# A change to a kernel

A Trainium2 kernel in raw Bass. Each change is traced through the code before it is run; then its result is given, and at the end why.

## The inputs

From the reference program:

~~~python
kernel_name = 'mk_recurrent_d2_jaxref_r8_0e49ab'
~~~

The reference program's inputs, by name, type and shape:

~~~text
L0_attn_x: float32 [4, 1024, 128]
L0_attn_w_attn: float32 [384, 128]
L0_attn_w_proj: float32 [128, 128]
L0_ffn_weight: float32 [128, 128]
L0_ffn_alpha: float32 [1]
L0_ffn_bias: float32 [128]
L1_attn_W_in: float32 [384, 128]
L1_attn_W_out: float32 [128, 128]
L1_ffn_router_w: float32 [8, 128]
L1_ffn_router_b: float32 [8]
L1_ffn_w1: float32 [8, 512, 128]
L1_ffn_b1: float32 [8, 512]
L1_ffn_w2: float32 [8, 128, 512]
L1_ffn_b2: float32 [8, 128]
L1_ffn_ln_w: float32 [128]
L1_ffn_ln_b: float32 [128]
~~~

## The kernel

This version passes the check below. Parts that the changes do not touch are left out, as marked.

~~~python
from contextlib import ExitStack
import concourse.bass as bass
import numpy as np
from concourse import mybir
F32 = mybir.dt.float32
F16 = mybir.dt.float16
BF16 = mybir.dt.bfloat16
ALU = mybir.AluOpType
ACT = mybir.ActivationFunctionType
AX = mybir.AxisListType
P = 128
B, T, C = 4, 1024, 128
NT = B * T // P
TAUS = T // P
H, D = 16, 8
W = 64
NG = 4
NPAIR = H // 2
VW = 32
EPS0 = 1e-5
IL = 4
NEG = -1e30
ORD = 5
SW = C + H
E, FF = 8, 512
FB = FF // P
CHEB1, CHEB2 = 7, 8
_ALPHA = np.arange(1, ORD + 2, dtype=np.float32) ** -1.5
_BETA = np.cumsum(_ALPHA[::-1])[::-1][1:].astype(np.float32)
BETA = [float(v) for v in _BETA / _BETA.sum()]
INV = float(D) ** -0.5
CLIP = 1.0 - 1e-6
R1, R2, R3, R4, R5 = (b ** 0.5 for b in BETA)
C3, C4, C5 = 4 * R3 / R1, 8 * R4, 16 * R5 / R1
SQUARED = (C3 ** 0.5) / R1
PARTS = [(0, 0), (1, 0), (0, 1)]
SLOT = 512
BLK = SLOT // P
PASSES = (2 * B * T - E) // SLOT + E
LEAD = 8
GATE = 5
assert LEAD + PASSES < NT
TCOLS = E * E + E + PASSES
class Tile:
    def __init__(self, t, m):
        self.static = isinstance(t, int)
        if self.static:
            t, m = (4 * t + m) // 4, (4 * t + m) % 4
        self.t, self.m = t, m
        self.batch = m % 4
        self.tau = t + m // 4
        self.index = t * 4 + m
        self.exists = not self.static or 0 <= self.index < NT
        self.first = self.static and self.tau == 0
    def before(self, lag):
        return Tile(self.t, self.m - lag)
    def count(self, per, k):
        return self.t * (4 * per) + (self.m * per + k)
class Stage:
    def __init__(self, sem, per=1):
        self.sem, self.per = sem, per
    def wait(self, engine, tile, k=None):
        if tile.static and tile.index < 0:
            return
        k = self.per if k is None else k
        if tile.static and tile.index >= NT:
            tile, k = Tile(TAUS - 1, 3), self.per
        engine.wait_ge(self.sem, tile.count(self.per, k))
def pipeline(engine, step, lags):
    for n in range(8):
        step(Tile(0, n))
    with engine.Fori(2, TAUS) as t:
        for k in range(4):
            step(Tile(t, k))
    for n in range(lags):
        step(Tile(TAUS, n))
def keys_steps(c):
    return CHEB1 * c - min(c, B)
def after(engine, sem, value):
    if value > 0:
        engine.wait_ge(sem, value)
def turn(engine, sem):
    engine.sem_inc(sem, 1)
def program(nc, x, proj_w, ffn_w, alpha, bias0, out_w, rope, eye, win_max, win_exp, pair_sel,
            router_w, router_b, cheb_w, cheb_out_w, tri, descend, earlier, slot_tab, experts_w, b1, b2, ln_w, ln_b, out):
    ctx = ExitStack()
    with ctx:
        def sb(name, shape, dt=F32):
            return ctx.enter_context(nc.sbuf_tensor(name, shape, dt))
        def bank(name, shape, dt=F32):
            return ctx.enter_context(nc.psum_tensor(name, shape, dt))
        def sem(name):
            return ctx.enter_context(nc.semaphore(name))
        def stage(name, per=1):
            return Stage(sem(name), per)
        x_all = sb("x_all", [P, NT, C])
        xn1_all = sb("xn1_all", [P, NT, C])
# ... lines 98 to 111 left out
        half_sb = sb("half_sb", [P, 1])
        early = sb("early", [P, 24 * P])
        early1 = sb("early1", [P, 5 * ORD * SW])
        kt = early1[:, 13 * P:25 * P].bitcast(F16).rearrange("p (b g t) -> p b g t", b=4, g=NG)
        xn, xnt, xn1, xn1t = (early[:, 4 * P * i:4 * P * i + 4 * P].rearrange("p (b c) -> p b c", b=4) for i in range(4))
        pair_sb = early[:, 16 * P:20 * P].bitcast(BF16).rearrange("p (i c) -> p i c", i=NPAIR)
        mm_sb = early[:, 20 * P:24 * P].bitcast(BF16).rearrange("p (b c) -> p b c", b=4)
        wp = early1[:, 0:4 * C]
        wraw, wneg = early1[:, 4 * C:5 * C], early1[:, 5 * C:6 * C]
# ... lines 121 to 157 left out
        rn = sb("rn", [P, 3, E])
        owner_f = sb("owner_f", [1, PASSES, E])
        owner = sb("owner", [1, PASSES], mybir.dt.int32)
        slots = sb("slots", [P, 2, NT], mybir.dt.int32)
        x16 = sb("x16", [P, NT, 2 * C], F16)
# ... lines 163 to 171 left out
        shift = sb("shift", [P, 3])
        kv = sb("kv", [P, 2, ORD * SW])
        pr = sb("pr", [P, ORD, SW])
        nd, oc, oct_ = yts[:, 0:SW], yn, ynt
        dn = sb("dn", [P, 2, H])
        stats2 = sb("stats2", [P, B, 6])
        mv2 = sb("mv2", [P, 2, B, 2])
        rstd2 = sb("rstd2", [P, 2, 2, B])
        eps2_sb = sb("eps2_sb", [P, B])
        m_ps = [bank(f"m_ps{i}", [P, NG, P]) for i in range(2)]
        e_ps = [bank(f"e_ps{i}", [P, 2, 2 * P]) for i in range(2)]
        p_ps = bank("p_ps", [P, 4 * C])
        q_ps = bank("q_ps", [P, 2 * NG, P], F16)
        t_ps = bank("t_ps", [P, 4, P])
        y_ps = bank("y_ps", [P, 4, P])
        tb_ps = t_ps[:, :, :].rearrange("p a b -> p (a b)").bitcast(BF16)
        carry = early[0:1, 0:B * ORD * SW].rearrange("p (b w) -> p b w", b=B)
        last_sb = early[:, 0:2 * ORD * SW].rearrange("p (b w) -> p b w", b=2)
        y2, e2, res0, acc0 = (xs[:, i, :, :, :].rearrange("p h s d -> p (h s d)").bitcast(F32).rearrange("p (b c) -> p b c", b=B)
                              for i in range(4))
        cheb = early1[:, :].rearrange("p (m j w) -> p j m w", m=5, j=ORD)
        xin, xg16 = (xs[:, 2 * i:2 * i + 2, :, :, :].rearrange("p b h s d -> p (b h s d)") for i in range(2))
        xin = xin.rearrange("p (i k c) -> p i k c", i=2, k=BLK)
        xg16 = xg16.rearrange("p (i s t) -> p i s t", i=2, s=2)
        ysb = rt[:, 0:4, :, :].rearrange("p k n e -> p (k n e)").rearrange("p (i k c) -> p i k c", i=2, k=BLK)
        s1_all = xn1t_all
        hid = [pexp[:, :, :, :].rearrange("p j a b -> p (j a b)"),
               vd[:, :, :, :, :].rearrange("p a b i w -> p (a b i w)")[:, 0:FB * B * P]]
        hid = [a.bitcast(F16).rearrange("p (s f t) -> p s f t", s=2, f=FB) for a in hid]
        gel = [rot[:, i, :, :].rearrange("p a b -> p (a b)") for i in range(2)] + \
              [qt[:, 2 * i:2 * i + 2, :, :].rearrange("p b g t -> p (b g t)").bitcast(F32) for i in range(2)]
        w16 = experts_sb[:, :, :].bitcast(F16).rearrange("p k (s c) -> p k s c", s=2)
        res1, acc1 = (gel[i].rearrange("p (b c) -> p b c", b=B) for i in range(2))
# ... lines 205 to 207 left out
        d_ps = [e_ps[i][:, :, :].rearrange("p a (h b) -> p (a h) b", b=P) for i in range(2)]
        cc_ps = [y_ps[:, :, :].rearrange("p a b -> p (a b)"), q_ps[:, :, :].rearrange("p a b -> p (a b)").bitcast(F32)]
        o_ps = p_ps[:, 3 * C:4 * C]
        xt_ps = t_ps[:, :, :].rearrange("p a b -> p (a b)").bitcast(F16)
        pos_ps = d_ps[0].rearrange("p b c -> p (b c)")
        xbuf = nc.dram_tensor("xbuf", (PASSES * SLOT, 2 * C), F16, kind="Internal").ap()
        ybuf = nc.dram_tensor("ybuf", (PASSES * SLOT, C), F32, kind="Internal").ap()
        s_carry = [sem(f"s_carry{b}") for b in range(B)]
        s_out = [sem(f"s_out{i}") for i in range(2)]
        s_late_weights = sem("s_late_weights")
# ... lines 218 to 291 left out
        s_y_copied = sem("s_y_copied")
        s_carry_copied = sem("s_carry_copied")
        s_oc_copied = sem("s_oc_copied")
        s_s1_copied = sem("s_s1_copied")
        s_cw_copied = sem("s_cw_copied")
        s_tanh = sem("s_tanh")
        s_keys = sem("s_keys")
        s_outs = sem("s_outs")
        s_biased = sem("s_biased")
# ... lines 301 to 309 left out
        def _(sp):
            xv = x.rearrange("b (t p) c -> p t b c", p=P)
            xo = x_all[:, :, :].rearrange("p (t b) c -> p t b c", b=B)
            weights = [(wp[:, 0:3 * C], proj_w), (wraw[:, :], ffn_w), (alpha_sb[:, :], alpha), (bias0_sb[:, :], bias0),
                       (wo[:, :], out_w), (rope_sb[:, :, :], rope), (eye_sb[:, :], eye), (rw[:, :], router_w),
                       (rb[:, :], router_b)]
            sp.dma_start(xo[:, 0, :, :], xv[:, 0, :, :]).then_inc(s_x[0], 16)
            for dst, src in weights:
                sp.dma_start(dst, src).then_inc(s_weights, 16)
            sp.dma_start(xo[:, 1, :, :], xv[:, 1, :, :]).then_inc(s_x[1], 16)
            for t in range(2, TAUS):
                sp.dma_start(xo[:, t, :, :], xv[:, t, :, :]).then_inc(s_x[2], 16)
            for dst, src in [(w_in[:, :], cheb_w), (w_out[:, :], cheb_out_w), (tri_sb[:, :], tri), (desc_sb[:, :], descend), (tab_sb[:, :], slot_tab),
                             (b1_sb[:, :, :], b1), (b2_sb[:, :], b2),
                             (lnw_sb[:, :], ln_w), (lnb_sb[:, :], ln_b)]:
                sp.dma_start(dst, src).then_inc(s_late_weights, 16)
            for e in range(E):
                k = slice(2 * FB * e, 2 * FB * e + 2 * FB)
                sp.dma_start(experts_sb[:, k, :], experts_w[:, k, :]).then_inc(s_experts, 16)
            sp.wait_ge(s_cleared, 1)
            for i in range(PASSES):
                sp.dma_start(xbuf[SLOT * i:SLOT * i + SLOT, :].rearrange("(k p) c -> p k c", p=P), zero_sb[:, :].unsqueeze(1).to_broadcast([P, BLK, 2 * C])).then_inc(s_zeroed, 16)
            def load_up(i):
                after(sp, s_gelu, 2 * FB * (i - 1))
                expert = sp.value_load(owner[0:1, i:i + 1], min_val=0, max_val=E - 1)
                sp.dma_start(wb1[:, i % 2, :, :, :], w16[:, bass.ds(expert * (2 * FB), FB), :, :]).then_inc(s_up_in[i % 2], 16)
                sp.dma_start(b1b[:, i % 2, :].unsqueeze(1), b1_sb[:, bass.ds(expert, 1), :]).then_inc(s_up_in[i % 2], 16)
            def load_down(i):
                after(sp, s_pass_done, i - 1)
                expert = sp.value_load(owner[0:1, i:i + 1], min_val=0, max_val=E - 1)
                sp.dma_start(wb2[:, i % 2, :, :, :], w16[:, bass.ds(expert * (2 * FB) + FB, FB), :, :]).then_inc(s_down_in[i % 2], 16)
            def load_rows(i):
                after(sp, s_rows_transposed, i - 1)
                sp.dma_start(xin[:, i % 2, :, :], xbuf[SLOT * i:SLOT * i + SLOT, :].rearrange("(k p) c -> p k c", p=P)).then_inc(s_rows_in[i % 2], 16)
            def carry_row(c):
                sp.wait_ge(s_carry_copied, c + 1)
                sp.dma_start(carry[0:1, c % B, :], last_sb[P - 1:P, c % 2, :]).then_inc(s_carry[c % B], 16)
            def store(i):
                sp.wait_ge(s_y_copied, i + 1)
                sp.dma_start(ybuf[SLOT * i:SLOT * i + SLOT, :].rearrange("(k p) c -> p k c", p=P), ysb[:, i % 2, :, :]).then_inc(s_rows_out[i % 2], 16)
            for c in range(LEAD - 1):
                carry_row(c)
            weights_split.wait(sp, Tile(TAUS - 1, 3))
            sp.wait_ge(s_owner, 1)
            for i in range(2):
                load_up(i)
                load_down(i)
            sp.wait_ge(s_scattered, 16 * 2 * NT)
            load_rows(0)
            load_rows(1)
            for c in range(LEAD - 1, NT):
                i = c - LEAD
                if -1 <= i < PASSES - 3:
                    load_rows(i + 3)
                if 0 <= i < PASSES - 2:
                    load_up(i + 2)
                if 0 < i <= PASSES:
                    store(i - 1)
                if c < NT - B:
                    carry_row(c)
                if 0 <= i < PASSES - 2:
                    load_down(i + 2)
            for n in range(TAUS):
                sp.wait_ge(s_result, n + 1)
                sp.dma_start(out.rearrange("b (t p) c -> p t b c", p=P)[:, n, :, :], res[n % 2]).then_inc(s_out[n % 2], 16)
            sp.wait_ge(s_out[0], 16 * TAUS // 2)
            sp.wait_ge(s_out[1], 16 * TAUS // 2)
        @block.gpsimd
        def _(pool):
            pool.dma_start(eye16_sb[:, :], eye).then_inc(s_masks, 16)
            pool.dma_start(eyeb_sb[:, :], eye).then_inc(s_masks, 16)
            pool.dma_start(winm_sb[:, :, :], win_max).then_inc(s_masks, 16)
            pool.dma_start(pair_sb[:, :, :], pair_sel).then_inc(s_masks, 16)
            pool.dma_start(early_sb[:, :], earlier).then_inc(s_masks, 16)
            for b in range(4):
                pool.dma_start(mm_sb[0:W, b, :], win_exp).then_inc(s_masks, 16)
            def step(head):
                n, l3, l4 = (head.before(i) for i in (1, 4, 6))
                if l4.exists:
                    xn1_ready.wait(pool, l4)
                    turn(pool, s_turn_pool)
                    nc.gpsimd.tensor_copy(xn1_all[:, l4.index, :].rearrange("p (a b) -> p a b", b=IL), xn1[:, l4.batch, :].rearrange("p (b a) -> p a b", b=IL)).then_inc(xn1_stored.sem, 1)
                    turn(pool, s_turn_pool)
                    nc.gpsimd.tensor_copy(x16[:, l4.index, 0:C].rearrange("p (a b) -> p a b", b=IL), xn1[:, l4.batch, :].rearrange("p (b a) -> p a b", b=IL)).then_inc(xn1_stored.sem, 1)
                    xn1_stored.wait(pool, l4, 2)
                    turn(pool, s_turn_pool)
                    nc.gpsimd.tensor_tensor(x16[:, l4.index, C:2 * C], xn1_all[:, l4.index, :], x16[:, l4.index, 0:C], ALU.subtract).then_inc(xn1_stored.sem, 1)
                    xn1t_copied.wait(pool, l4)
                    turn(pool, s_turn_pool)
                    nc.gpsimd.tensor_copy(xn1t_all[:, l4.index, :], xn1t[:, l4.batch, :]).then_inc(xn1_stored.sem, 1)
                if n.exists:
                    weighted.wait(pool, n.before(4))
                    values_placed.wait(pool, n.before(4))
                    turn(pool, s_turn_pool)
                    nc.gpsimd.tensor_copy(vd[:, n.batch, 0, :, :], vd[:, n.batch, 2, :, :]).then_inc(values_kept.sem, 1)
                    high_ready.wait(pool, n)
                    qk_transposed.wait(pool, n.before(4))
                    turn(pool, s_turn_pool)
                    nc.gpsimd.tensor_copy(xs[:, n.batch, 0:H, 2, :], xs[:, n.batch, 0:H, 0, :]).then_inc(parts_doubled.sem, 1)
                    turn(pool, s_turn_pool)
                    nc.gpsimd.tensor_copy(xs[:, n.batch, H:2 * H, 1, :], xs[:, n.batch, H:2 * H, 0, :]).then_inc(parts_doubled.sem, 1)
                if head.exists:
                    stats_ready.wait(pool, head)
                    turn(pool, s_turn_pool)
                    nc.gpsimd.tensor_scalar(rstd[:, head.batch, 0:1], mv[:, head.batch, 1:2], EPS0, None, ALU.add).then_inc(rstd_ready.sem, 1)
                    rstd_ready.wait(pool, head, 1)
                    nc.gpsimd.tensor_tensor(rstd[:, head.batch, 1:2], rstd[:, head.batch, 0:1], half_sb[:, 0:1], ALU.pow).then_inc(rstd_ready.sem, 1)
                if l3.exists:
                    if l3.static and l3.index == 0:
                        pool.wait_ge(s_experts, 16 * E)
                    blocks = bass.ds(l3.index * 2, 2)
                    weights_split.wait(pool, l3.before(1))
                    turn(pool, s_turn_pool)
                    nc.gpsimd.tensor_copy(split_sb[:, :, 0, :], experts_sb[:, blocks, :]).then_inc(weights_split.sem, 1)
                    weights_split.wait(pool, l3, 1)
                    turn(pool, s_turn_pool)
                    nc.gpsimd.tensor_tensor(split_sb[:, :, 1, :], experts_sb[:, blocks, :], split_sb[:, :, 0, :], ALU.subtract).then_inc(weights_split.sem, 1)
                    weights_split.wait(pool, l3, 2)
                    turn(pool, s_turn_pool)
                    nc.gpsimd.tensor_copy(w16[:, blocks, :, :], split_sb[:, :, :, :]).then_inc(weights_split.sem, 1)
                    gate_steps.wait(pool, l3, 8)
                    turn(pool, s_turn_pool)
                    nc.gpsimd.tensor_scalar(rstd1[:, l3.batch, 0:1], mv1[:, l3.batch, 1:2], 1.0 / C, EPS0, ALU.mult, ALU.add).then_inc(rstd1_ready.sem, 1)
                    rstd1_ready.wait(pool, l3, 1)
                    nc.gpsimd.tensor_tensor(rstd1[:, l3.batch, 1:2], rstd1[:, l3.batch, 0:1], half_sb[:, 0:1], ALU.pow).then_inc(rstd1_ready.sem, 1)
            pipeline(pool, step, 6)
            def scatter(n):
                for k in range(2):
                    nc.gpsimd.indirect_dma_start(xbuf, bass.IndirectOffsetOnAxis(ap=slots[:, k, n:n + 1], axis=0), x16[:, n, :], None).then_inc(s_scattered, 16)
            def low_parts(i):
                for f in range(FB):
                    pool.wait_ge(s_gelu, 2 * (FB * i + f) + 2)
                    after(pool, s_pass_done, i - 1)
                    nc.gpsimd.tensor_tensor(hid[i % 2][:, 1, f, :], gel[f], hid[i % 2][:, 0, f, :], ALU.subtract).then_inc(s_low, 1)
            def gather(n):
                for b in range(B):
                    for k in range(2):
                        nc.gpsimd.indirect_dma_start(yg[:, 2 * (B * n + b) + k, :], None, ybuf,
                                                     bass.IndirectOffsetOnAxis(ap=slots[:, k, B * n + b:B * n + b + 1], axis=0)).then_inc(s_gathered[n], 16)
            def deviation(n):
                pool.wait_ge(s_spread, B * (n + 1))
                nc.gpsimd.tensor_tensor(rstd2[:, n % 2, 0, :], mv2[:, n % 2, :, 1], eps2_sb[:, :], ALU.add).then_inc(s_rstd2, 1)
                pool.wait_ge(s_rstd2, 2 * n + 1)
                nc.gpsimd.tensor_tensor(rstd2[:, n % 2, 1, :], rstd2[:, n % 2, 0, :], half_sb[:, 0:1].to_broadcast([P, B]), ALU.pow).then_inc(s_rstd2, 1)
            pool.wait_ge(xn1_stored.sem, 4 * NT)
            pool.wait_ge(s_zeroed, 16 * PASSES)
            pool.wait_ge(s_slots, 1)
            for n in range(NT):
                scatter(n)
            for i in range(PASSES):
                low_parts(i)
            pool.wait_ge(s_rows_out[0], 16 * ((PASSES + 1) // 2))
            pool.wait_ge(s_rows_out[1], 16 * (PASSES // 2))
            gather(0)
            gather(1)
            for n in range(TAUS):
                deviation(n)
                if n + 2 < TAUS:
                    gather(n + 2)
        @block.scalar
        def _(act):
            def step(head):
                n, l2, l3, l4 = (head.before(i) for i in (1, 3, 4, 6))
                def exponentials(j):
                    scored.wait(act, l2, j + 1)
                    weighted.wait(act, l2.before(1), j + 1)
                    nc.scalar.activation(pexp[:, j, :, :], e_ps[j % 2][:, :, :], ACT.Exp,
                                         scale=float(D) ** -0.5).then_inc(exp_ready.sem, 1)
                if l3.exists:
                    gate_in_ready.wait(act, l3)
                    gate_steps.wait(act, l3.before(1), 1)
                    nc.scalar.activation(ez[:, :], z[:, l3.batch, :], ACT.Tanh, scale=0.5).then_inc(gate_exp_ready.sem, 1)
                if l2.exists:
                    exponentials(0)
                xn_transposed.wait(act, n)
                if l4.exists:
                    xn1_transposed.wait(act, l4)
                    routed.wait(act, l4.before(2))
                    xn1_stored.wait(act, l4.before(2))
                    nc.scalar.copy(xn1t[:, l4.batch, :], t_ps[:, 0, :]).then_inc(xn1t_copied.sem, 1)
                if n.exists:
                    projected.wait(act, n.before(4))
                    nc.scalar.copy(xnt[:, n.batch, :], t_ps[:, 1, :]).then_inc(xnt_copied.sem, 1)
                if l2.exists:
                    exponentials(1)
                if n.exists:
                    gate_in_ready.wait(act, n)
                    values_kept.wait(act, n)
                    for blk in range(2):
                        for a in range(2):
                            src = p_ps[W * blk:W * blk + W, 2 * C:3 * C].rearrange("p (i a d) -> p i a d", a=2, d=D)
                            nc.scalar.copy(vd[W * a:W * a + W, n.batch, 1 + blk, :, 9 * a:9 * a + D],
                                           src[:, :, a, :]).then_inc(values_placed.sem, 1)
                    rotated.wait(act, n, 4)
                    qk_transposed.wait(act, n.before(4))
                    parts_doubled.wait(act, n.before(4))
                    nc.scalar.copy(xs[:, n.batch, :, 0, :],
                                   rot[:, n.batch % 2, 0, :].rearrange("p (h d) -> p h d", d=D)).then_inc(high_ready.sem, 1)
                if l2.exists:
                    exponentials(2)
                if l3.exists:
                    yn_transposed.wait(act, l3)
                    out_projected.wait(act, l3.before(1))
                    nc.scalar.copy(ynt[:, :], t_ps[:, 3, :]).then_inc(ynt_copied.sem, 1)
                if l2.exists:
                    exponentials(3)
                if n.exists:
                    scored.wait(act, n.before(4))
                    qk_copied.wait(act, n.before(4))
                    nc.scalar.copy(kt[:, n.batch, :, 0:W], kt[:, n.batch, :, P:W + P]).then_inc(qk_copied.sem, 1) if not n.first else \
                        nc.scalar.copy(kt[:, n.batch, :, 0:W], kt[:, n.batch, :, 0:W]).then_inc(qk_copied.sem, 1)
                    qk_transposed.wait(act, n)
                    nc.scalar.copy(qt[:, n.batch, :, :], q_ps[:, 0:NG, :]).then_inc(qk_copied.sem, 1)
                    qk_copied.wait(act, n, 1)
                    nc.scalar.copy(kt[:, n.batch, :, W:W + P], q_ps[:, NG:2 * NG, :]).then_inc(qk_copied.sem, 1)
                if l2.exists:
                    weighted.wait(act, l2)
                    y_transposed.wait(act, l2.before(1))
                    nc.scalar.copy(yts[:, :], y_ps[:, 0:2, :].rearrange("p a b -> p (a b)")).then_inc(yt_copied.sem, 1)
            act.wait_ge(s_cleared, 1)
            nc.scalar.activation(ez[:, 0:1], ones_sb[:, 0:1], ACT.Exp)
# ... lines 531 to 539 left out
            def v_copy(c):
                act.wait_ge(s_projected2, c + 1)
                after(act, s_keys, keys_steps(c - 1) if c > 1 else 0)
                nc.scalar.copy(vs[:, c % 2, :], p_ps[:, 2 * C:3 * C]).then_inc(s_v_copied, 1)
            def polynomials(c):
                t = cheb[:, :, c % 3:4 + c % 2:3 + c % 2 - c % 3, :]
                act.wait_ge(s_clipped, c + 1)
                after(act, s_keys, keys_steps(c - 1) + 3 if c else 0)
                nc.scalar.activation(poly[:, 0, :, :], t[:, 0, :, 0:C], ACT.Square, scale=SQUARED).then_inc(s_squares, 1)
                act.wait_ge(s_squares, c + 1)
                nc.scalar.activation(poly[:, 1, :, :], poly[:, 0, :, :], ACT.Square, scale=C5 ** 0.5 / C3, bias=shift[:, 1:2])
                nc.scalar.activation(poly[:, 2, :, :], poly[:, 0, :, :], ACT.Square, scale=C4 ** 0.5 / C3, bias=shift[:, 2:3])
                nc.scalar.activation(t[:, 1, :, 0:C], poly[:, 0, :, :], ACT.Identity, scale=2 * R2 / C3, bias=shift[:, 0:1]).then_inc(s_poly, 1)
            def last_copy(c):
                if not 0 <= c < NT - B:
                    return
                act.wait_ge(s_outs, CHEB2 * c + 2)
                if c >= 2:
                    act.wait_ge(s_carry[(c - 2) % B], 16 * ((c - 2) // B + 1))
                nc.scalar.copy(last_sb[96:P, c % 2, 0:3 * SW], cc_ps[0][96:P, 0:3 * SW])
                nc.scalar.copy(last_sb[96:P, c % 2, 3 * SW:5 * SW], cc_ps[1][96:P, 0:2 * SW]).then_inc(s_carry_copied, 1)
            def oc_copy(c):
                act.wait_ge(s_oc_transposed, c + 1)
                after(act, s_projected_out, c)
                nc.scalar.copy(oct_[:, :], o_ps).then_inc(s_oc_copied, 1)
            def s1_copy(c):
                act.wait_ge(s_projected_out, c + 1)
                nc.scalar.mul(s1_all[:, c, :], o_ps, 0.5).then_inc(s_s1_copied, 1)
            def gelus(i, f):
                if not 0 <= i < PASSES:
                    return
                g = FB * i + f
                act.wait_ge(s_hidden, g + 1)
                after(act, s_low, g - FB + 1)
                if f == 0:
                    act.wait_ge(s_up_in[i % 2], 32 * (i // 2 + 1))
                nc.scalar.activation(gel[f], u_ps[f % 2], ACT.Gelu, bias=b1b[:, i % 2, f:f + 1]).then_inc(s_gelu, 1)
                after(act, s_pass_done, i - 1)
                nc.scalar.activation(hid[i % 2][:, 0, f, :], u_ps[f % 2], ACT.Gelu, bias=b1b[:, i % 2, f:f + 1]).then_inc(s_gelu, 1)
            def rows_copy(i):
                if not 0 <= i < PASSES:
                    return
                act.wait_ge(s_rows_transposed, i + 1)
                after(act, s_hidden, FB * (i - 1))
                nc.scalar.copy(xg16[:, i % 2, :, :].rearrange("p s t -> p (s t)"), xt_ps).then_inc(s_rows_copied, 1)
            def y_copy(i):
                if not 0 <= i < PASSES:
                    return
                act.wait_ge(s_pass_done, i + 1)
                after(act, s_rows_out[i % 2], 16 * (i // 2))
                nc.scalar.copy(ysb[:, i % 2, :, :], d_ps[i % 2]).then_inc(s_y_copied, 1)
            v_copy(0)
            v_copy(1)
            polynomials(0)
            polynomials(1)
            for c in range(NT):
                i = c - LEAD
                last_copy(c - 1)
                if c:
# ... lines 599 to 616 left out
            def cw_copy(n):
                act.wait_ge(s_cw_transposed, n + 1)
                after(act, s_bias_summed, n - 1)
                nc.scalar.copy(cwt[:, n % 2, :, :], m_ps[n % 2][0:E, :, :]).then_inc(s_cw_copied, 1)
            cw_copy(0)
            cw_copy(1)
# ... lines 623 to 628 left out
        def _(pe):
# ... lines 630 to 634 left out
            def window(n, j):
                c = j // 2
                ps = m_ps[j % 2]
                maxima_ready.wait(pe, n.before(1), 3 + j) if j < 2 else maxima_ready.wait(pe, n, j - 1)
                nc.tensor.matmul(ps[:, :, :], eyeb_sb[:, :], winm_sb[:, :, :], start=True, stop=True)
                if n.first and c == 0:
                    nc.tensor.matmul(ps[:, :, 0:W], eyeb_sb[:, :], hide_sb[:, :, :], start=False, stop=True, skip_group_check=True)
# ... lines 642 to 654 left out
            def offsets(n, j):
                jp, gg = j // 2, j % 2
                ps = e_ps[j % 2]
                maxima_placed.wait(pe, n)
                exp_ready.wait(pe, n.before(1), 3 + j) if j < 2 else exp_ready.wait(pe, n, j - 1)
                for i in range(2):
                    nc.tensor.matmul(ps[:, i, :], pair_sb[:, jp * NG + 2 * gg + i, :], mm_sb[:, n.batch, :],
                                     start=i == 0, stop=True, skip_group_check=True)
                    if n.first:
                        nc.tensor.matmul(ps[:, i, P:P + W], eyeb_sb[:, :], hide_sb[:, 0, :], start=False, stop=True, skip_group_check=True)
# ... lines 665 to 697 left out
            def step(head):
# ... lines 699 to 748 left out
                if n.exists:
# ... lines 750 to 752 left out
                    qk_copied.wait(pe, l1)
                    if n.static and n.index == 0:
                        pe.wait_ge(s_masks, 16 * 9)
                    for i in range(2 * NG):
# ... lines 757 to 782 left out
            def count():
                pe.wait_ge(s_route_steps, 12 + 1)
                pe.wait_ge(s_masks, 16 * 9)
                columns = ms[:, :, :].rearrange("p n e -> p (n e)")
                nc.tensor.matmul(pos_ps[:, 0:(NT + 1) * E], early_sb[:, :], columns, start=True, stop=False)
                for k in range(1, NT + 1):
                    last = nc.tensor.matmul(pos_ps[:, k * E:(NT + 1) * E], onesb_sb[:, :], columns[:, 0:(NT + 1 - k) * E],
                                            start=False, stop=k == NT)
                last.then_inc(s_counted, 1)
            def project(c):
                after(pe, s_v_copied, c)
                after(pe, s_clipped, c)
                after(pe, s_s1_copied, c - 2)
                nc.tensor.matmul(p_ps[:, 0:3 * C], xn1t_all[:, c, :], w_in[:, :], start=True, stop=True).then_inc(s_projected2, 1)
            def sums(c):
                pe.wait_ge(s_keys, keys_steps(c + 1))
                after(pe, s_outs, CHEB2 * (c - 1) + 2 if c else 0)
                after(pe, s_carry_copied, min(c, NT - B))
                nc.tensor.matmul(cc_ps[0][:, 0:3 * SW], tri_sb[:, :], kv[:, c % 2, 0:3 * SW], start=True, stop=True)
                nc.tensor.matmul(cc_ps[1][:, 0:2 * SW], tri_sb[:, :], kv[:, c % 2, 3 * SW:5 * SW], start=True, stop=True).then_inc(s_summed, 1)
            def transpose_out(c):
                pe.wait_ge(s_outs, CHEB2 * (c + 1))
                pe.wait_ge(s_v_copied, min(c + 3, NT))
                pe.wait_ge(s_clipped, min(c + 3, NT))
                after(pe, s_s1_copied, c)
                nc.tensor.transpose(o_ps, oc[:, :], eye_sb[:, :]).then_inc(s_oc_transposed, 1)
            def project_out(c):
                pe.wait_ge(s_oc_copied, c + 1)
                nc.tensor.matmul(o_ps, oct_[:, :], w_out[:, :], start=True, stop=True).then_inc(s_projected_out, 1)
            def transpose_rows(i):
                if not 0 <= i < PASSES:
                    return
                pe.wait_ge(s_rows_in[i % 2], 16 * (i // 2 + 1))
                after(pe, s_rows_copied, i)
                for part in range(2):
                    for k in range(BLK):
                        at = part * SLOT + k * P
                        last = nc.tensor.transpose(xt_ps[:, at:at + P], xin[:, i % 2, k, part * C:part * C + C], eye16_sb[:, :])
                last.then_inc(s_rows_transposed, 1)
            def up(i, f):
                if not 0 <= i < PASSES:
                    return
                g = FB * i + f
                after(pe, s_gelu, 2 * (g - 1))
                pe.wait_ge(s_rows_copied, i + 1)
                pe.wait_ge(s_up_in[i % 2], 32 * (i // 2 + 1))
                for k, (a, b) in enumerate(PARTS):
                    last = nc.tensor.matmul(u_ps[f % 2], wb1[:, i % 2, f, a, :], xg16[:, i % 2, b, :], start=k == 0, stop=k == len(PARTS) - 1)
                last.then_inc(s_hidden, 1)
            def down(i, b):
                if not 0 <= i < PASSES:
                    return
                pe.wait_ge(s_low, FB * (i + 1))
                pe.wait_ge(s_down_in[i % 2], 16 * (i // 2 + 1))
                after(pe, s_y_copied, i - 1)
                for f in range(FB):
                    for k, (w, x) in enumerate(PARTS):
                        last = nc.tensor.matmul(d_ps[i % 2][:, b, :], hid[i % 2][:, x, f, b * P:b * P + P], wb2[:, i % 2, f, w, :],
                                                start=f == 0 and k == 0, stop=f == FB - 1 and k == len(PARTS) - 1)
                if b == BLK - 1:
                    last.then_inc(s_pass_done, 1)
# ... lines 844 to 850 left out
            for c in range(NT):
                i = c - LEAD
                if i == -1:
                    pe.wait_ge(s_slots, 1)
# ... lines 855 to 862 left out
                down(i, 1)
                sums(c)
                if c + 2 < NT:
                    project(c + 2)
# ... lines 867 to 874 left out
            def bias_terms(n):
                after(pe, s_cw_copied, n - 1)
                for b in range(B):
                    last = nc.tensor.transpose(m_ps[n % 2][0:E, b, :], cw[:, B * n + b, :], eye_sb[:, :])
                last.then_inc(s_cw_transposed, 1)
                pe.wait_ge(s_cw_copied, n + 1)
                after(pe, s_biased, n - 1)
                for b in range(B):
                    last = nc.tensor.matmul(d_ps[n % 2][:, b, :], cwt[:, n % 2, b, :], b2_sb[:, :], start=True, stop=True)
                last.then_inc(s_bias_summed, 1)
            pe.wait_ge(s_gelu, 2 * FB * PASSES)
            pe.wait_ge(s_y_copied, PASSES)
            for n in range(TAUS):
                bias_terms(n)
        @block.vector
        def _(dve):
# ... lines 891 to 905 left out
            dve.wait_ge(s_weights, 16 * 9)
            nc.vector.tensor_reduce(wsum[:, 0:1], wraw[:, :], AX.X, ALU.add, apply_absolute_value=True).then_inc(s_ternary_steps, 1)
            dve.wait_ge(s_abs_summed, 1)
            nc.vector.tensor_scalar(wsum[:, 1:2], t_ps[:, 0, 0:1], 1.0 / (C * C), 0.7, ALU.mult, ALU.mult).then_inc(s_ternary_steps, 1)
# ... lines 910 to 915 left out
            def maxima(n, j):
                max_scored.wait(dve, n, j + 1)
                max_transposed.wait(dve, n.before(4))
                nc.vector.tensor_reduce(mneg[:, n.batch, j // 2, (j % 2) * NG:(j % 2) * NG + NG], m_ps[j % 2][:, :, :],
                                        AX.X, ALU.max, negate=True).then_inc(maxima_ready.sem, 1)
            def step(head):
                n, l1, l3, l4 = (head.before(i) for i in (1, 2, 4, 6))
# ... lines 923 to 1002 left out
                if l3.exists:
# ... lines 1004 to 1012 left out
                    gate_steps.wait(dve, l3, 7)
                    nc.vector.tensor_reduce(mv1[:, l3.batch, 1:2], sg[:, :], AX.X, ALU.add).then_inc(gate_steps.sem, 1)
            for n in range(8):
                step(Tile(0, n))
# ... lines 1017 to 1023 left out
            def link(ins):
                route[0] += 1
                ins.then_inc(s_route_steps, 1)
                dve.wait_ge(s_route_steps, route[0])
            def wide(ap):
                return ap.unsqueeze(2).to_broadcast([P, NT, E])
            logits_ready.wait(dve, Tile(TAUS, 0))
            dve.wait_ge(s_late_weights, 16 * 9)
            steps = tab_sb[:, 0:E].unsqueeze(1).to_broadcast([P, E, E])
            lower = tab_sb[:, E:E + E * E].rearrange("p (a b) -> p a b", b=E)
            passes = tab_sb[0:1, E + E * E:TCOLS].unsqueeze(2).to_broadcast([1, PASSES, E])
            left = logits[:, :, :]
            for k in range(2):
                link(nc.vector.tensor_reduce(rs[:, 2 * k, :], left, AX.X, ALU.max))
                link(nc.vector.tensor_tensor(rt[:, 0, :, :], left, wide(rs[:, 2 * k, :]), ALU.is_equal))
                link(nc.vector.tensor_tensor(rt[:, 1, :, :], rt[:, 0, :, :], desc_sb[:, :].unsqueeze(1).to_broadcast([P, NT, E]), ALU.mult))
                link(nc.vector.tensor_reduce(rs[:, 1, :], rt[:, 1, :, :], AX.X, ALU.max))
                link(nc.vector.tensor_tensor(rt[:, 2 + k, :, :], rt[:, 1, :, :], wide(rs[:, 1, :]), ALU.is_equal))
                if k == 0:
# ... lines 1043 to 1051 left out
            link(nc.vector.tensor_tensor(cells, totals, steps, ALU.is_gt))
            link(nc.vector.tensor_reduce(rn[:, 0, :], cells, AX.X, ALU.add))
            link(nc.vector.tensor_tensor(cells, rn[:, 0, :].unsqueeze(1).to_broadcast([P, E, E]), lower, ALU.mult))
            link(nc.vector.tensor_reduce(rn[:, 1, :], cells, AX.X, ALU.add))
            link(nc.vector.tensor_scalar(rn[:, 2, :], rn[:, 1, :], float(SLOT), None, ALU.mult))
            link(nc.vector.tensor_tensor(rt[:, 0, :, :], pos_ps[:, 0:NT * E].rearrange("p (n e) -> p n e", e=E),
                                         rn[:, 2, :].unsqueeze(1).to_broadcast([P, NT, E]), ALU.add))
            for k in range(2):
                link(nc.vector.tensor_tensor(rt[:, 1, :, :], rt[:, 0, :, :], rt[:, 2 + k, :, :], ALU.mult))
                link(nc.vector.tensor_reduce(rs[:, k, :], rt[:, 1, :, :], AX.X, ALU.add))
            nc.vector.tensor_copy(slots[:, :, :], rs[:, 0:2, :]).then_inc(s_slots, 1)
            link(nc.vector.tensor_tensor(rn[:, 2, :], rn[:, 1, :], rn[:, 0, :], ALU.add))
            link(nc.vector.tensor_tensor(owner_f[:, :, :], rn[0:1, 2, :].unsqueeze(1).to_broadcast([1, PASSES, E]), passes, ALU.is_le))
            link(nc.vector.tensor_reduce(rk[0:1, 0:PASSES], owner_f[:, :, :], AX.X, ALU.add))
            nc.vector.tensor_scalar(owner[:, :], rk[0:1, 0:PASSES], float(E - 1), None, ALU.min).then_inc(s_owner, 1)
            def weights_of_two():
                dve.wait_ge(s_route_exp, 1)
                link(nc.vector.tensor_scalar(rs[:, 6, :], rs[:, 5, :], 1.0, None, ALU.add))
                link(nc.vector.reciprocal(rs[:, 7, :], rs[:, 6, :]))
                link(nc.vector.tensor_tensor(rs[:, 6, :], rs[:, 5, :], rs[:, 7, :], ALU.mult))
                link(nc.vector.tensor_tensor(rt[:, 2, :, :], rt[:, 2, :, :], wide(rs[:, 7, :]), ALU.mult))
                link(nc.vector.tensor_tensor(rt[:, 3, :, :], rt[:, 3, :, :], wide(rs[:, 6, :]), ALU.mult))
                link(nc.vector.tensor_tensor(cw[:, :, :], rt[:, 2, :, :], rt[:, 3, :, :], ALU.add))
                link(nc.vector.memset(eps2_sb[:, :], 1e-12))
            def clip(c):
                dve.wait_ge(s_v_copied, c + 1)
                t = cheb[:, :, c % 3:4 + c % 2:3 + c % 2 - c % 3, :]
                nc.vector.tensor_scalar(t[:, 0, :, 0:C], p_ps[:, 0:2 * C].rearrange("p (a c) -> p a c", a=2), R1 * CLIP, -R1 * CLIP,
                                        ALU.min, ALU.max).then_inc(s_clipped, 1)
            def cheb_keys(c):
                at = [keys_steps(c)]
                def done(ins, wait=True):
                    at[0] += 1
                    ins.then_inc(s_keys, 1)
                    if wait:
                        dve.wait_ge(s_keys, at[0])
                dve.wait_ge(s_poly, c + 1)
                t = cheb[:, :, c % 3:4 + c % 2:3 + c % 2 - c % 3, :]
                sums = kv[:, c % 2, :].rearrange("p (j w) -> p j w", w=SW)
                done(nc.vector.tensor_scalar(t[:, 3, :, 0:C], poly[:, 2, :, :], -R4, None, ALU.add), False)
                done(nc.vector.scalar_tensor_tensor(t[:, 2, :, 0:C], poly[:, 0, :, :], -0.75 * C3, t[:, 0, :, 0:C], ALU.add, ALU.mult), False)
                done(nc.vector.scalar_tensor_tensor(t[:, 4, :, 0:C], poly[:, 1, :, :], -0.078125 * C5, t[:, 0, :, 0:C], ALU.add, ALU.mult))
                after(dve, s_summed, c - 1)
                done(nc.vector.tensor_tensor(sums[:, :, 0:C], t[:, :, 1, 0:C], vs[:, c % 2, :].unsqueeze(1).to_broadcast([P, ORD, C]), ALU.mult), False)
                done(nc.vector.tensor_reduce(sums[:, :, C:SW], t[:, :, 1, 0:C].rearrange("p j (h d) -> p j h d", d=D), AX.X, ALU.add), c >= B)
                if c >= B:
                    dve.wait_ge(s_carry[c % B], 16 * (c // B))
                    done(nc.vector.tensor_tensor(kv[0:1, c % 2, :], kv[0:1, c % 2, :], carry[0:1, c % B, :], ALU.add), False)
                done(nc.vector.tensor_reduce(t[:, :, 0, C:SW], t[:, :, 0, 0:C].rearrange("p j (h d) -> p j h d", d=D), AX.X, ALU.add), False)
                assert at[0] == keys_steps(c + 1)
            def cheb_out(c):
                at = [CHEB2 * c]
                def done(ins, wait=True):
                    at[0] += 1
                    ins.then_inc(s_outs, 1)
                    if wait:
                        dve.wait_ge(s_outs, at[0])
                q = cheb[:, :, c % 3, :]
                dve.wait_ge(s_keys, keys_steps(c + 1))
                dve.wait_ge(s_summed, c + 1)
                done(nc.vector.tensor_tensor(pr[:, 0:3, :], q[:, 0:3, :], cc_ps[0][:, 0:3 * SW].rearrange("p (j w) -> p j w", w=SW), ALU.mult), False)
                done(nc.vector.tensor_tensor(pr[:, 3:5, :], q[:, 3:5, :], cc_ps[1][:, 0:2 * SW].rearrange("p (j w) -> p j w", w=SW), ALU.mult))
                done(nc.vector.tensor_tensor(pr[:, 0:2, :], pr[:, 0:2, :], pr[:, 2:4, :], ALU.add))
                done(nc.vector.tensor_tensor(nd[:, :], pr[:, 0, :], pr[:, 1, :], ALU.add))
                done(nc.vector.tensor_tensor(nd[:, :], nd[:, :], pr[:, 4, :], ALU.add))
                done(nc.vector.tensor_scalar(dn[:, 0, :], nd[:, C:SW], 1e-7, None, ALU.add))
                done(nc.vector.reciprocal(dn[:, 1, :], dn[:, 0, :]))
                after(dve, s_oc_transposed, c)
                done(nc.vector.tensor_tensor(oc[:, :].rearrange("p (h d) -> p h d", d=D), nd[:, 0:C].rearrange("p (h d) -> p h d", d=D),
                                             dn[:, 1, :].unsqueeze(2).to_broadcast([P, H, D]), ALU.mult))
                assert at[0] == CHEB2 * (c + 1)
            clip(0)
            clip(1)
# ... lines 1125 to 1152 left out
            def gate(n):
                at = [GATE * n]
                def done(ins):
                    at[0] += 1
                    ins.then_inc(s_gate, 1)
                    dve.wait_ge(s_gate, at[0])
                a, m, r = acc[n % 2], mv2[:, n % 2, :, :], res[n % 2]
                dve.wait_ge(s_rstd2, 2 * n + 2)
                for b in range(B):
                    last = nc.vector.tensor_scalar(y2[:, b, :], a[:, b, :], m[:, b, 0:1], rstd2[:, n % 2, 1, b:b + 1], ALU.subtract, ALU.mult)
                done(last)
                done(nc.vector.tensor_tensor(y2[:, :, :], y2[:, :, :], lnw_sb[:, :].unsqueeze(1).to_broadcast([P, B, C]), ALU.mult))
                done(nc.vector.tensor_tensor(y2[:, :, :], y2[:, :, :], lnb_sb[:, :].unsqueeze(1).to_broadcast([P, B, C]), ALU.add))
                after(dve, s_out[n % 2], 16 * (n // 2))
                done(nc.vector.tensor_tensor(r, y2[:, :, :], s1_all[:, B * n:B * n + B, :], ALU.mult))
                dve.wait_ge(s_tanh, n + 1)
                done(nc.vector.scalar_tensor_tensor(r, e2[:, :, :], 1.0, r, ALU.add, ALU.mult))
                nc.vector.tensor_tensor(r, r, x_all[:, B * n:B * n + B, :], ALU.add).then_inc(s_result, 1)
                assert at[0] == GATE * (n + 1)
# ... lines 1172 to 1177 left out
def constants():
# ... lines 1179 to 1184 left out
    before, own = np.where(k >= q, 0, NEG), np.where(k <= q, 0, NEG)
    win_max = np.tile(np.concatenate([before, own], 1)[:, None, :], (2, NG, 1))
# ... lines 1187 to 1194 left out
    return {"rope": np.ascontiguousarray(rope), "eye": np.eye(P, dtype=f), "win_max": win_max.astype(f),
            "win_exp": win_exp.astype(f), "pair_sel": sel.astype(f),
            "tri": np.triu(np.ones((P, P), f)), "descend": np.tile(np.arange(E, 0, -1).astype(f), (P, 1)),
            "earlier": np.triu(np.ones((P, P), f), 1), "slot_tab": np.tile(tab.astype(f), (P, 1))}
def kernel(L0_attn_x, L0_attn_w_attn, L0_attn_w_proj, L0_ffn_weight, L0_ffn_alpha, L0_ffn_bias, L1_attn_W_in,
# ... lines 1200 to 1209 left out
    def rows(a):
        return np.tile(np.asarray(a)[None, :], (P, 1))
# ... lines 1212 to 1231 left out
    for name, a in arrays.items():
        given[f"in_{name}"] = a = np.ascontiguousarray(a)
        args[name] = nc.dram_tensor(f"in_{name}", a.shape, mybir.dt.from_np(a.dtype), kind="ExternalInput").ap()
    args["out"] = nc.dram_tensor("out_0", (B, T, C), F32, kind="ExternalOutput").ap()
# ... lines 1236 to 1238 left out
~~~

## The check

Each version is built for the chip and then run in the instruction-level simulator with its race detector on. The run must end, and the outputs must be finite and agree with the reference within bounds. A version can fail by a data race, a semaphore race, a deadlock, NaN or inf, wrong values, a read of memory that it has not written, or a refusal by the build. The simulator fills memory that was never written with NaN and refuses most reads of bytes that still belong to an earlier tile.

## Change 1, to the kernel above

~~~diff
--- before.py
+++ after.py
@@ -24,7 +24,7 @@
 SW = C + H
 E, FF = 8, 512
 FB = FF // P
-CHEB1, CHEB2 = 7, 8
+CHEB1, CHEB2 = 6, 8
 _ALPHA = np.arange(1, ORD + 2, dtype=np.float32) ** -1.5
 _BETA = np.cumsum(_ALPHA[::-1])[::-1][1:].astype(np.float32)
 BETA = [float(v) for v in _BETA / _BETA.sum()]
@@ -75,7 +75,7 @@
     for n in range(lags):
         step(Tile(TAUS, n))
 def keys_steps(c):
-    return CHEB1 * c - min(c, B)
+    return CHEB1 * c
 def after(engine, sem, value):
     if value > 0:
         engine.wait_ge(sem, value)
@@ -185,8 +185,7 @@
         t_ps = bank("t_ps", [P, 4, P])
         y_ps = bank("y_ps", [P, 4, P])
         tb_ps = t_ps[:, :, :].rearrange("p a b -> p (a b)").bitcast(BF16)
-        carry = early[0:1, 0:B * ORD * SW].rearrange("p (b w) -> p b w", b=B)
-        last_sb = early[:, 0:2 * ORD * SW].rearrange("p (b w) -> p b w", b=2)
+        last_sb = early[:, 0:B * ORD * SW].rearrange("p (b w) -> p b w", b=B)
         y2, e2, res0, acc0 = (xs[:, i, :, :, :].rearrange("p h s d -> p (h s d)").bitcast(F32).rearrange("p (b c) -> p b c", b=B)
                               for i in range(4))
         cheb = early1[:, :].rearrange("p (m j w) -> p j m w", m=5, j=ORD)
@@ -341,14 +340,9 @@
             def load_rows(i):
                 after(sp, s_rows_transposed, i - 1)
                 sp.dma_start(xin[:, i % 2, :, :], xbuf[SLOT * i:SLOT * i + SLOT, :].rearrange("(k p) c -> p k c", p=P)).then_inc(s_rows_in[i % 2], 16)
-            def carry_row(c):
-                sp.wait_ge(s_carry_copied, c + 1)
-                sp.dma_start(carry[0:1, c % B, :], last_sb[P - 1:P, c % 2, :]).then_inc(s_carry[c % B], 16)
             def store(i):
                 sp.wait_ge(s_y_copied, i + 1)
                 sp.dma_start(ybuf[SLOT * i:SLOT * i + SLOT, :].rearrange("(k p) c -> p k c", p=P), ysb[:, i % 2, :, :]).then_inc(s_rows_out[i % 2], 16)
-            for c in range(LEAD - 1):
-                carry_row(c)
             weights_split.wait(sp, Tile(TAUS - 1, 3))
             sp.wait_ge(s_owner, 1)
             for i in range(2):
@@ -365,8 +359,6 @@
                     load_up(i + 2)
                 if 0 < i <= PASSES:
                     store(i - 1)
-                if c < NT - B:
-                    carry_row(c)
                 if 0 <= i < PASSES - 2:
                     load_down(i + 2)
             for n in range(TAUS):
@@ -436,8 +428,14 @@
             def scatter(n):
                 for k in range(2):
                     nc.gpsimd.indirect_dma_start(xbuf, bass.IndirectOffsetOnAxis(ap=slots[:, k, n:n + 1], axis=0), x16[:, n, :], None).then_inc(s_scattered, 16)
+            def add_carry(c):
+                pool.wait_ge(s_keys, keys_steps(c) + 5)
+                pool.wait_ge(s_carry_copied, c - B + 1)
+                pool.dma_start(kv[0:1, c % 2, :], last_sb[P - 1:P, c % B, :], accum_op=ALU.add).then_inc(s_carry[c % B], 16)
             def low_parts(i):
                 for f in range(FB):
+                    if f == 2:
+                        add_carry(i + LEAD)
                     pool.wait_ge(s_gelu, 2 * (FB * i + f) + 2)
                     after(pool, s_pass_done, i - 1)
                     nc.gpsimd.tensor_tensor(hid[i % 2][:, 1, f, :], gel[f], hid[i % 2][:, 0, f, :], ALU.subtract).then_inc(s_low, 1)
@@ -456,8 +454,12 @@
             pool.wait_ge(s_slots, 1)
             for n in range(NT):
                 scatter(n)
+                if n % 4 == 1 and 4 * 3 < n < 4 * 7:
+                    add_carry(n // 4 + 1)
             for i in range(PASSES):
                 low_parts(i)
+            for c in range(PASSES + LEAD, NT):
+                add_carry(c)
             pool.wait_ge(s_rows_out[0], 16 * ((PASSES + 1) // 2))
             pool.wait_ge(s_rows_out[1], 16 * (PASSES // 2))
             gather(0)
@@ -554,10 +556,9 @@
                 if not 0 <= c < NT - B:
                     return
                 act.wait_ge(s_outs, CHEB2 * c + 2)
-                if c >= 2:
-                    act.wait_ge(s_carry[(c - 2) % B], 16 * ((c - 2) // B + 1))
-                nc.scalar.copy(last_sb[96:P, c % 2, 0:3 * SW], cc_ps[0][96:P, 0:3 * SW])
-                nc.scalar.copy(last_sb[96:P, c % 2, 3 * SW:5 * SW], cc_ps[1][96:P, 0:2 * SW]).then_inc(s_carry_copied, 1)
+                after(act, s_carry[c % B], 16 * (c // B))
+                nc.scalar.copy(last_sb[96:P, c % B, 0:3 * SW], cc_ps[0][96:P, 0:3 * SW])
+                nc.scalar.copy(last_sb[96:P, c % B, 3 * SW:5 * SW], cc_ps[1][96:P, 0:2 * SW]).then_inc(s_carry_copied, 1)
             def oc_copy(c):
                 act.wait_ge(s_oc_transposed, c + 1)
                 after(act, s_projected_out, c)
@@ -798,6 +799,7 @@
                 pe.wait_ge(s_keys, keys_steps(c + 1))
                 after(pe, s_outs, CHEB2 * (c - 1) + 2 if c else 0)
                 after(pe, s_carry_copied, min(c, NT - B))
+                after(pe, s_carry[c % B], 16 * (c // B))
                 nc.tensor.matmul(cc_ps[0][:, 0:3 * SW], tri_sb[:, :], kv[:, c % 2, 0:3 * SW], start=True, stop=True)
                 nc.tensor.matmul(cc_ps[1][:, 0:2 * SW], tri_sb[:, :], kv[:, c % 2, 3 * SW:5 * SW], start=True, stop=True).then_inc(s_summed, 1)
             def transpose_out(c):
@@ -1093,10 +1095,7 @@
                 done(nc.vector.scalar_tensor_tensor(t[:, 4, :, 0:C], poly[:, 1, :, :], -0.078125 * C5, t[:, 0, :, 0:C], ALU.add, ALU.mult))
                 after(dve, s_summed, c - 1)
                 done(nc.vector.tensor_tensor(sums[:, :, 0:C], t[:, :, 1, 0:C], vs[:, c % 2, :].unsqueeze(1).to_broadcast([P, ORD, C]), ALU.mult), False)
-                done(nc.vector.tensor_reduce(sums[:, :, C:SW], t[:, :, 1, 0:C].rearrange("p j (h d) -> p j h d", d=D), AX.X, ALU.add), c >= B)
-                if c >= B:
-                    dve.wait_ge(s_carry[c % B], 16 * (c // B))
-                    done(nc.vector.tensor_tensor(kv[0:1, c % 2, :], kv[0:1, c % 2, :], carry[0:1, c % B, :], ALU.add), False)
+                done(nc.vector.tensor_reduce(sums[:, :, C:SW], t[:, :, 1, 0:C].rearrange("p j (h d) -> p j h d", d=D), AX.X, ALU.add), False)
                 done(nc.vector.tensor_reduce(t[:, :, 0, C:SW], t[:, :, 0, 0:C].rearrange("p j (h d) -> p j h d", d=D), AX.X, ALU.add), False)
                 assert at[0] == keys_steps(c + 1)
             def cheb_out(c):
~~~

### Trace

1. Hunks in order.
   - `CHEB1` 7→6 and `keys_steps(c)` = 6c: the counts of `s_keys`.
   - `carry` goes. `last_sb` grows from 2 to 4 slots of 720 columns in `early`.
   - SP loses `carry_row` and both its call sites.
   - Pool gains `add_carry`, an accumulating DMA from `last_sb` row 127 into `kv` row 0. It is called in the scatter loop, in `low_parts` at f == 2, and in a tail loop.
   - `last_copy` uses slot c % B and waits for `s_carry[c % B]` >= 16*(c//B).
   - `sums(c)` gains a wait on `s_carry[c % B]`.
   - `cheb_keys` loses its carry add, that add's wait, and the conditional wait of the fifth step.

2. Count of `s_keys`. `cheb_keys` now has three polynomial `done` calls, two into `sums`, and one into `t[:, :, 0, C:SW]`, so 6 for every c. The assert `at[0] == keys_steps(c + 1)` holds: 6 at c=0, 30 at c=4, 192 at c=31. `polynomials` waits for `keys_steps(c - 1) + 3`, still the third step. The other users follow the function, so the counts agree.

3. Which carries are added? B=4, NT=32, PASSES = 8184//512 + 8 = 23. The scatter condition `n % 4 == 1 and 12 < n < 28` gives n = 13, 17, 21, 25, so c = 4, 5, 6, 7. `low_parts(i)` gives c = 8 to 30. The tail `range(31, 32)` gives c = 31. Each c from 4 to 31 appears once, 28 in all, which equals NT - B, the number of `last_copy` calls that pass their guard.

4. `s_carry[b]` values. c = 4 brings semaphore 0 to 16, and `sums(4)` waits for 16*(4//4) = 16. c = 8 brings it to 32, and `sums(8)` waits for 32. c = 31 brings semaphore 3 to 112 = 16*7. Could two DMAs on one semaphore be in flight and meet a wait early? The Trainium skill's DMA page warns of that. `add_carry(8)` waits for `s_carry_copied` >= 5, so `last_copy(4)` has run. That needs `cheb_out(4)`, then `s_summed`, then `sums(4)`, which waited for the full 16. The increments are serial.

5. Does the accumulate see a finished destination? It reads `kv[0:1, c % 2, :]`. The fourth step writes columns 0:C of each j and the fifth writes C:SW, so all 720 are written. `pool.wait_ge(s_keys, keys_steps(c) + 5)` needs five increments, all from the strict-FIFO VectorE queue and attached to the instructions. The sixth step writes only `t`. The removed VectorE wait stood ahead of the removed add, whose ordering now lies on Pool. The write-before-accumulate order holds.

6. Does anything touch that `kv` half while the DMA runs? `sums(c)` now waits for the full semaphore before it reads. `cheb_keys(c+2)` has `after(dve, s_summed, c + 1)`, so it overwrites only after `sums(c)`. `cheb_keys(c+1)` uses the other half. The DMA page warns that nothing holds the bytes between an accumulate's read and its write; no other access comes in that interval.

7. The `last_sb` slot. `add_carry(c)` reads slot c % 4 after `s_carry_copied` >= c - 3, which is `last_copy(c - 4)`; its increment sits on the second copy, and ScalarE's queue is FIFO. `last_copy(c)` reuses the slot after `s_carry[c % B]` reaches 16*(c//B), the increment of that same read. For c < 4 there is no earlier reader of `last_sb`. Slot and semaphore agree.

8. Aliasing. 4*5*144 = 2880 columns, within the 3072 of `early`. Slots 2 and 3 take columns 1440 to 2879 at partitions 96 to 127, newly over the end of `xn1`, `xn1t`, `pair_sb` and part of `mm_sb`. Who still reads those? The printed PE readers of `pair_sb` and `mm_sb` belong to the pipeline, ahead of `sums(0)` on PE. Pool copies `xn1t` into `xn1t_all`, which `project` reads. `last_copy(2)` comes after `cheb_out(2)`, later than all of these. The wait that orders `project` after the Pool copy is in left-out lines and is unaltered. Row 127 of all 720 columns is written before it is read.

9. Legality. Accumulate during DMA is SWDGE only, and the queue is `pool`. Source and destination are F32 SBUF of shape [1, 720], so there is no cast. Partition 127 to partition 0 is ordinary DMA work. The order of carry and local sum is a commutative fp32 addition.

10. Deadlock in the scatter loop. SP's `load_rows(0)` waits for all 64 scatters, the last 12 of which now wait behind `add_carry(7)`. That needs `s_keys` >= 47 and `s_carry_copied` >= 4. `cheb_keys(7)` needs `s_poly` 8 and `s_summed` 6. The latter is `sums(5)`; the former goes back to `project(7)`, issued on PE at c = 5. If VectorE first runs `cheb_out(6)`, `sums(6)` is needed too. A row transpose on PE before `sums(6)` would close a cycle. The printed hints put the first one at c = 7: SP's `load_rows(i + 3)` at i = -1 waits for one transpose, and PE waits for `s_slots` at i == -1. The exact line is left out. `add_carry(4)` itself needs only `sums(0)`, `s_slots` and zeroing DMAs that SP issues beforehand.

11. Deadlock in the passes. At c = i + 8, `down(i, 1)` precedes `sums(c)` and needs every low part of pass i, hence `add_carry(c)`. That needs `cheb_keys(c)`, fed by `project(c)` at PE iteration c - 2 and by `sums(c - 2)`, and `last_copy(c - 4)`. If `cheb_out(c - 1)` comes first on VectorE, its `sums(c - 1)` is in the preceding PE iteration. Low parts 0 and 1 come ahead of it and need only gelus of pass i. For i = 0: `add_carry(8)` needs `s_keys` 53 and `s_carry_copied` 5. For i = 22: c = 30. For c = 31 no down remains, and the tail call comes after `low_parts(22)` and before the `s_rows_out` waits. No cycle appears in printed lines.

12. The removed SP waits guarded only the carry DMAs. SP's loads and stores keep their own waits, and no printed line still names `carry` or waits for a `carry_row` transfer.

13. Weighing: the counts, slot reuse and accumulate ordering close. The riskiest new access is the accumulating DMA into `kv` row 0, closed by `keys_steps(c) + 5` ahead of it and by the `s_carry` wait in `sums` behind it. The remaining doubt is a hang from Pool's in-order waits against the left-out loop order. The forecast is a pass.

Verdict before the run: it passes the check (chance of passing: 82 in 100).

### Result

The version passed the check. It also gave the right result on a Trainium2 chip.

## Why change 1 passed

A near version deadlocked:

~~~text
DeadlockException: Deadlock detected!
simulate(): machine quiescent with 22 timeline(s) still parked — deadlock:
  core 0 I-11843: parked on SemWait { wait: SyncWait { sync_type: semaphore, id: 180, ant_name: Some("s_summed"), wait_mode: sem_ge_imm, wait_value: Some(32), wait_reg: None }, receive_overhead_ns: 7 }
  core 0 I-1281: parked on SemWait { wait: SyncWait { sync_type: semaphore, id: 208, ant_name: Some("s_result"), wait_mode: sem_ge_imm, wait_value: Some(1), wait_reg: None }, receive_overhead_ns: 0 }
[cut]
~~~

From that version to this one:

~~~diff
--- before.py
+++ after.py
@@ -459,4 +459,6 @@
             for i in range(PASSES):
                 low_parts(i)
+            for c in range(PASSES + LEAD, NT):
+                add_carry(c)
             pool.wait_ge(s_rows_out[0], 16 * ((PASSES + 1) // 2))
             pool.wait_ge(s_rows_out[1], 16 * (PASSES // 2))
~~~

The easiest break is an uncounted carry. `sums(c)` on PE now has `after(pe, s_carry[c % B], 16 * (c // B))`, so each c from 4 to 31 needs its own `add_carry(c)` on Pool.

The scatter loop issues c = 4 to 7. `low_parts` issues c = 8 to 30, because PASSES is 23 and LEAD is 8. Only c = 31 is left, and `for c in range(PASSES + LEAD, NT): add_carry(c)` issues it.

The near version lacks that loop. There `s_carry[3]` stops after c = 7, 11, 15, 19, 23 and 27, at 96, while `sums(31)` waits for 112. `s_summed` therefore stays at 31. The message shows a wait for `s_summed` >= 32, which is `dve.wait_ge(s_summed, c + 1)` in `cheb_out(31)`, and SP's first wait for `s_result` >= 1 behind it. The PE wait itself is likely among the cut lines.

The deciding rule is the code's own count: every wait value needs that many increments. The accumulate is also bounded on both sides: `keys_steps(c) + 5` puts it after both writes into `kv`, and the `s_carry` wait puts it before the matmuls that read them.

The trace in hindsight. The forecast was right. Step 3 decided it, by finding c = 31 in the tail loop, together with step 4's 112.

Step 10, "`add_carry(4)` itself needs only `sums(0)`", is false: `s_keys` >= 29 includes `cheb_keys(4)`, whose `after(dve, s_summed, c - 1)` waits for 3, hence `sums(2)`.

Step 4, "That needs `cheb_out(4)`", and step 8, "comes after `cheb_out(2)`", are too strong: `last_copy` waits for `s_outs` 34 and 18, the first two of each call's eight increments. These already follow the `s_summed` wait, so both orders hold.

Step 8 leaned on left-out lines for the order before `project`, and steps 10 and 11 on left-out loop order. The pass settles the hang doubt for the simulated run, and the correct chip run agrees.

To carry over. When a carry moves to another engine's loop with a shorter trip count, list every index that the new calls cover and compare the last semaphore total with the last wait. Here the leftover index 31 needs the tail loop.
